# A change to a kernel

A Trainium2 kernel in raw Bass. Each change is traced through the code before it is run; then its result is given, and at the end why.

## The inputs

From the reference program:

~~~python
kernel_name = 'mk_decoder_preln_d1_seqx_r4_88b04d'
~~~

The reference program's inputs, by name, type and shape:

~~~text
x: float32 [4, 512, 256]
ctx_1024: float32 [4, 1601, 256]
L0_attn_wq: float32 [256, 256]
L0_attn_bq: float32 [256]
L0_attn_wk: float32 [256, 256]
L0_attn_bk: float32 [256]
L0_attn_wv: float32 [256, 256]
L0_attn_bv: float32 [256]
L0_attn_wo: float32 [256, 256]
L0_attn_bo: float32 [256]
L0_attn_gamma: float32 [256]
L0_attn_beta: float32 [256]
L0_xattn_Wq: float32 [256, 256]
L0_xattn_Wk: float32 [256, 256]
L0_xattn_Wv: float32 [256, 256]
L0_xattn_Wo: float32 [256, 256]
L0_ffn_gate_w: float32 [8, 256]
L0_ffn_w1: float32 [8, 256, 256]
L0_ffn_b1: float32 [8, 256]
L0_ffn_w2: float32 [8, 256, 256]
L0_ffn_b2: float32 [8, 256]
L0_ffn_w3: float32 [8, 256, 256]
L0_ffn_b3: float32 [8, 256]
L0_ffn_sw1: float32 [512, 256]
L0_ffn_sw2: float32 [512, 256]
L0_ffn_sw3: float32 [256, 512]
~~~

## The kernel

This version passes the check below. Parts that the changes do not touch are left out, as marked.

~~~python
from contextlib import nullcontext
import numpy as np
import concourse.bass as bass
from concourse import mybir
F32 = mybir.dt.float32
BF16 = mybir.dt.bfloat16
I32 = mybir.dt.int32
U32 = mybir.dt.uint32
ACT = mybir.ActivationFunctionType
ALU = mybir.AluOpType
AX = mybir.AxisListType
ds = bass.ds
P = 128
B, S, D = 4, 512, 256
SK = 1601
HEADS, HD = 16, 16
TOK = B * S
TILES = TOK // P
KC = D // P
SKP = 1664
XT = (SK + P - 1) // P
# ... lines 22 to 24 left out
ST = S // P
GROUPS = 16
PARTS = 3
# ... lines 28 to 30 left out
EXPERTS, HID, INNER = 8, 256, 512
# ... lines 32 to 38 left out
    def at(self, off, shape, dt=F32):
        n = int(np.prod(shape))
        w = n if dt != BF16 else (n + 1) // 2
        assert off + w <= self.words, (off, w, self.words)
        v = self.t[:, off:off + w]
        if dt != F32:
            v = v.bitcast(dt)
        if dt == BF16 and 2 * w != n:
            v = v[:, 0:n]
        if len(shape) > 1:
            names = [f"a{i}" for i in range(len(shape))]
            v = v.rearrange(f"p ({' '.join(names)}) -> p {' '.join(names)}", **dict(zip(names, shape)))
        return v, off + w
def build(nc, x, ctxT, w_self, bqk, bv, bo, gamma, beta, w_cross, wo_cross, gate, w13, b13, w2, b2, sw12, sw3,
# ... lines 53 to 63 left out
    arena = Arena(nc.alloc_sbuf_tensor("arena", [P, WORDS], F32), WORDS)
    xt, o = arena.at(0, (TILES, D))
    o_xn = o
    xn, o = arena.at(o, (TILES, D))
    xT, o = arena.at(o, (KC, TOK))
    ctxn = xT.rearrange("p c t -> p (c t)").rearrange("p (t d) -> p t d", d=D)
    cT, _ = arena.at(o_xn, (GROUPS, S))
# ... lines 71 to 86 left out
    lower, o = arena.at(o, (EXPERTS, EXPERTS))
    before, o = arena.at(o, (P,))
# ... lines 89 to 93 left out
    wox, _ = arena.at(o_w, (4, D))
# ... lines 95 to 99 left out
    base = o
    vself, o = arena.at(base, (TILES, 4, ST, HD))
    qx_s, o = arena.at(o, (2, HEADS, S), BF16)
    kx_s, o = arena.at(o, (2, HEADS, S), BF16)
    kraw, o = arena.at(o, (HEADS, S), BF16)
    o_p = max(o, base + GROUPS * XT * 64 + 8448)
    vcross, o = arena.at(base, (GROUPS, XT, 64))
# ... lines 107 to 113 stand in the diff
    parts, _ = arena.at(o_p, (4, PARTS, S), BF16)
    rest, _ = arena.at(o_p + 4 * PARTS * S // 2, (2, S))
    nmax, o = arena.at(o, (2, 16), BF16)
    cxT, _ = arena.at(o_p, (2, KC, P))
    assert o <= WORDS
    w13_sb, o = arena.at(base, (EXPERTS, KC, 2 * HID))
# ... lines 120 to 129 left out
    scaled, _ = arena.at(base, (2, TILES, D))
    act_h, o = arena.at(o, (2, INNER))
    hT, o = arena.at(o, (2, INNER))
    assert o <= WORDS, o
    lg, o = arena.at(o_w, (TILES, EXPERTS))
# ... lines 135 to 142 stand in the diff
    run_a, o = arena.at(o, (TILES, EXPERTS))
    run_b, o = arena.at(o, (TILES, EXPERTS))
    total, o = arena.at(o, (TILES, EXPERTS))
    place, o = arena.at(o, (TILES, EXPERTS))
    over, o = arena.at(o, (EXPERTS, TILES))
    n_tiles, o = arena.at(o, (EXPERTS,))
    first, o = arena.at(o, (EXPERTS,))
    last, o = arena.at(o, (EXPERTS,))
    prior, o = arena.at(o, (EXPERTS, EXPERTS))
# ... lines 152 to 158 left out
    weight, o = arena.at(o, (2, TILES))
    assert o <= base
    PS = nc.alloc_psum_tensor("psum", [P, 8, 512], F32)
    made = {}
    def sem(name):
        if name not in made:
            made[name] = nc.alloc_semaphore(name)
        return made[name]
    def bc(ap, shape):
        return ap.broadcast_to(shape)
    x_tiles = x.rearrange("(t p) d -> p t d", p=P)
    out_tiles = out.rearrange("(t p) d -> p t d", p=P)
    def sp_first_loads(sp):
        sp.dma_start(ident, ident_in).then_inc(sem("ident_in"), 16)
        for q in range(4):
            sp.dma_start(xt[:, 4 * q:4 * q + 4], x_tiles[:, 4 * q:4 * q + 4]).then_inc(sem(f"x_in{q}"), 16)
# ... lines 175 to 178 left out
        for dst, src in ((bo_bc, bo), (ga_bc, gamma), (be_bc, beta)):
            sp.dma_start(dst, src.broadcast_to((P, D))).then_inc(sem("w_self_in"), 16)
        sp.wait_ge(sem("constants"), 5)
        sp.dma_start(gate_sb[:, :, 0:EXPERTS], gate.rearrange("(c p) e -> p c e", p=P)).then_inc(sem("gate_in"), 16)
        sp.dma_start(lower, lower_in.rearrange("(o e) f -> o e f", o=1).broadcast_to((P, EXPERTS, EXPERTS))) \
            .then_inc(sem("gate_in"), 16)
        sp.dma_start(before, before_in).then_inc(sem("gate_in"), 16)
        sp.dma_start(steps, steps_in.broadcast_to((P, SLOT_TILES))).then_inc(sem("gate_in"), 16)
    W_SELF = 7 * 16
    def dve_norm(v, n, src, ready, finish):
        for q in range(5):
            if q < 4:
                for t in range(4 * q, 4 * q + 4):
                    ready(v, t)
                for t in range(4 * q, 4 * q + 4):
                    v.bn_stats(stats[:, t], src[:, t]).then_inc(sem("ln_stats"), 1)
# ... lines 195 to 203 left out
    def into(src, dst):
        def finish(v, tiles):
            for t in tiles:
                v.tensor_scalar(dst[:, t], src[:, t], mv[:, t, 0:1], rstd[:, t:t + 1], ALU.subtract,
                                ALU.mult).then_inc(sem("ln_out"), 1)
# ... lines 209 to 213 left out
    def pe_transpose(pe, turn):
        for i in range(8):
            q, c = i // 2, i % 2
            pe.wait_ge(sem("ln_out"), TILES * turn + 4 * q + 4)
            if i >= 4:
                pe.wait_ge(sem("xT"), 8 * turn + i - 3)
# ... lines 220 to 225 left out
    def act_turned(a, turn, i):
        q, c = i // 2, i % 2
        a.wait_ge(sem("xT_ps"), 8 * turn + i + 1)
        a.copy(xT[:, c, 512 * q:512 * q + 512], PS[:, i % 4, :]).then_inc(sem("xT"), 1)
# ... lines 230 to 232 left out
                act_std(a, n, q)
            if q >= 1:
                act_turned(a, turn, 2 * q - 2)
                act_turned(a, turn, 2 * q - 1)
# ... lines 237 to 243 stand in the diff
                if before:
                    before(pe, it, j)
                pe.wait_ge(sem("cut_rest"), it * len(jobs) + base + j + 1)
# ... lines 247 to 255 stand in the diff
                i = it * len(jobs) + base + j
                a.wait_ge(sem("cut_ps"), i + 1)
                a.wait_ge(sem(f"cut_sent{j % 4}"), it * (len(jobs) // 4 * LOT) + (base // 4 + j // 4 + 1) * LOT)
                a.activation(parts[:, j % 4, 0, 0:width], PS[:, j % 4, 0:width], ACT.Identity,
# ... lines 260 to 267 stand in the diff
        with times(v, its) as it:
            jobs = plan(it)
            for j, (_, _, width, bias, _) in enumerate(jobs):
                i = it * len(jobs) + base + j
                v.wait_ge(sem("cut_hi"), i + 1)
                v.scalar_tensor_tensor(rest[:, j % 2, 0:width], PS[:, j % 4, 0:width],
                                       0.0 if bias is None else bias, parts[:, j % 4, 0, 0:width], ALU.add,
                                       ALU.subtract).then_inc(sem("cut_rest"), 1)
                v.wait_ge(sem("cut_mid"), i + 1)
                v.tensor_tensor(parts[:, j % 4, 2, 0:width], rest[:, j % 2, 0:width], parts[:, j % 4, 1, 0:width],
                                ALU.subtract).then_inc(sem("cut_lo"), 1)
    def sp_split(sp, base, its, plan):
        if base == 0:
            for k in range(4):
                sp.sem_inc(sem(f"cut_sent{k}"), LOT)
        with times(sp, its) as it:
            jobs = plan(it)
            for j, (_, _, width, _, targets) in enumerate(jobs):
# ... lines 286 to 294 stand in the diff
            for w in range(2):
                rows = qk_self[ds(it, 1), w, :, half * P:half * P + P, :].rearrange("b s p t -> p (b s) t")
                jobs.append((lambda c, w=w, half=half: wqk[:, w, c, half * P:half * P + P],
                             lambda c: xT[:, c, ds(it * S, S)], S, bqk_sb[:, w, half:half + 1],
                             [(0, 64, rows[0:64]), (64, P, rows[64:P])]))
        return jobs
# ... lines 301 to 304 left out
    def plan_q(it):
        jobs = []
# ... lines 307 to 312 left out
    def plan_k(it):
        jobs = []
# ... lines 315 to 322 left out
    J_SELF, J_K, J_Q = 4 * B, 8 * B, 2 * B
    def pe_vself(pe):
        for t in range(TILES):
            bank, off = (t // 2) % 8, (t % 2) * D
            if t == 0:
                pe.wait_ge(sem("constants"), 1)
                pe.wait_ge(sem("cut_rest"), 4 + J_SELF)
# ... lines 330 to 335 left out
    def move_vself(e, copy, done, mine):
        for half in range(2):
            e.wait_ge(sem("vself_ps"), half + 1)
            for gh in (2 * mine, 2 * mine + 1):
                for g in range(4):
                    src = PS[32 * gh:32 * gh + 32, 4 * half:4 * half + 4, :].rearrange(
                        "p k (t j g d) -> p (k t) j g d", t=2, j=ST, g=4)[:, :, :, g]
                    dst = vself[32 * g:32 * g + 32, 8 * half:8 * half + 8, gh]
                    copy(dst, src).then_inc(done, 1)
    class Attention:
# ... lines 346 to 355 left out
        def s(self, name):
            return sem(f"{self.n}_{name}")
# ... lines 358 to 361 left out
                return kx_s[0:self.rows, gl // 4, 4 * (gl % 4) + gh, P * j:P * j + P]
            return kx_c[0:self.rows, gl % 2, gh, P * j:P * j + self.keys(j)]
        def queries(self, gl, gh):
            if self.selfa:
# ... lines 366 to 379 stand in the diff
                for r in range(6):
                    rows, part = slice(HD * r, HD * r + HD), of[r]
                    if self.selfa:
                        dst = kraw[rows] if w else qx_s[rows, k]
                        src = qk_self[ds(blk, 1), w, part].rearrange("b (c d) t -> (b d) c t", d=HD)
                    elif w == 0:
                        dst = qx_c[rows, k]
                        src = q_cross[ds(blk, 1), part].rearrange("b (g d) t -> (b d) g t", d=HD)
# ... lines 388 to 394 stand in the diff
            if eng is nc.gpsimd:
# ... lines 396 to 404 stand in the diff
                for r in range(6):
                    sp.dma_start(kraw[HD * r:HD * r + HD],
                                 qk_self[B - 1, 1, K_PART[r]].rearrange("(c d) t -> d c t", d=HD)) \
                        .then_inc(self.s("kraw"), 16)
        def pool(self, pool):
            with pool.Fori(0, self.its) as it:
                for gl in range(self.per):
                    pool.wait_ge(self.s("u_free"), it * self.per + gl + 1)
                    if self.selfa:
                        src = vself[:, ds(it * self.per + gl, 1)].rearrange("p a h j d -> p (a h) j d")
                        dst = vg[:, gl % 2, 0:ST, :, 0:HD].rearrange("p j h d -> p h j d")
                    else:
                        src = vcross[:, ds(it * self.per + gl, 1)].rearrange("p a j (h d) -> p (a j) h d", h=4)
                        dst = vg[:, gl % 2, :, :, 0:HD]
                    pool.sem_inc(sem("pool_turn"), 1)
                    if self.selfa:
                        pool.tensor_copy(dst, src).then_inc(self.s("values"), 1)
                    else:
                        pool.tensor_copy(dst[:, 0:XT - 1], src[:, 0:XT - 1]).then_inc(self.s("values"), 1)
                        pool.tensor_copy(dst[0:XLAST, XT - 1], src[0:XLAST, XT - 1]).then_inc(self.s("values"), 1)
        def pe(self, pe):
            if self.shifted:
                pe.sem_inc(self.s("rows_free"), 2)
            pe.sem_inc(self.s("weighed"), 2)
            with pe.Fori(0, self.its) as it:
                units = [(gl, j) for gl in range(self.per) for j in range(self.tiles)]
                first = it * len(units)
# ... lines 432 to 440 left out
        def scores(self, pe, it, u, lu, gl, j):
            if gl % self.block == 0 and j == 0:
                pe.wait_ge(self.s(f"loaded{gl // self.block}"), it * (16 * self.dmas) + 16 * self.dmas)
                if self.selfa:
                    pe.wait_ge(self.s("ordered"), it * 2 + gl // 4 + 2)
            for half in range(2):
                pe.wait_ge(self.s("exp"), u * 2 + half + 5 - self.since(2 * lu + half))
# ... lines 448 to 452 left out
            if gl % self.block == self.block - 1 and j == self.tiles - 1:
                pe.wait_ge(self.s("scores"), u * 2 + 2)
                pe.sem_inc(self.s("rows_free"), 1)
# ... lines 456 to 467 left out
        def act(self, a):
            a.sem_inc(self.s("exp"), 4)
            with a.Fori(0, self.its) as it:
                units = [(gl, j) for gl in range(self.per) for j in range(self.tiles)]
                for lu, (gl, j) in enumerate(units):
                    u = it * len(units) + lu
                    m = self.keys(j)
                    for half in range(2):
                        if half == 0:
                            a.wait_ge(self.s("weighed"), u + 1)
                        a.wait_ge(self.s("scores"), u * 2 + half + 1)
                        b0 = 2 * self.buffer(2 * lu + half)
                        a.activation(probs[0:m, lu % 2, 2 * half:2 * half + 2], PS[0:m, b0:b0 + 2, :],
                                     ACT.Exp, scale=SCALE).then_inc(self.s("exp"), 1)
        def dve(self, v):
# ... lines 483 to 491 stand in the diff
                    b = gl % 2
                    if self.selfa and gl % 4 == 1:
                        self.order(v, it * 2 + (gl // 4 + 1), (gl // 4 + 1) % 2)
                    v.wait_ge(self.s("weighed"), g * self.tiles + self.tiles + 2)
                    v.transpose(turned[:, b], PS[:, 6 + b, :]).then_inc(self.s("u_free"), 1)
                    v.wait_ge(self.s("u_free"), g + 3)
                    blocks = turned[:, b].rearrange("p (c e) -> p c e", e=32)
                    v.reciprocal(recip[:, b], blocks[:, :, HD]).then_inc(self.s("step"), 1)
                    v.tensor_reduce(low[:, ds(g, 1)], blocks[:, :, HD], AX.X, ALU.min).then_inc(self.s("step"), 1)
# ... lines 501 to 504 left out
                    if self.selfa:
                        dst = ctxn[:, ds(g, 1)].rearrange("p a (c e) -> p (a c) e", e=HD)
                        v.tensor_tensor(dst, blocks[:, :, 0:HD], r, ALU.mult).then_inc(self.s("step"), 1)
                    else:
                        dst = normed[:, b].rearrange("p (c e) -> p c e", e=32)[:, :, 0:HD]
                        v.tensor_tensor(dst, blocks[:, :, 0:HD], r, ALU.mult).then_inc(self.s("step"), 1)
# ... lines 511 to 515 left out
        def dve_check(self, v, n):
            v.wait_ge(self.s("step"), self.steps * GROUPS)
            if self.selfa:
                v.wait_ge(self.s("ordered"), B + 2)
            v.tensor_reduce(good[:, 0:1], low, AX.X, ALU.min).then_inc(sem(f"{n}_step"), 1)
            v.tensor_reduce(good[:, 1:2], high, AX.X, ALU.max).then_inc(sem(f"{n}_step"), 1)
            v.wait_ge(sem(f"{n}_step"), 2)
            v.tensor_scalar(good[:, 2:3], good[:, 0:1], DEN_LOW, None, ALU.is_ge).then_inc(sem(f"{n}_step"), 1)
            v.wait_ge(sem(f"{n}_step"), 3)
            v.scalar_tensor_tensor(good[:, 3:4], good[:, 1:2], DEN_HIGH, good[:, 2:3], ALU.is_le,
                                   ALU.mult).then_inc(sem(f"{n}_good"), 1)
# ... lines 527 to 531 left out
    class Maxima:
        def __init__(self, n, att):
            self.n, self.a = n, att
        def sp(self, sp):
            a = self.a
            with sp.Fori(0, a.its) as it:
                for k in range(a.per // a.block):
                    a.loads(sp, it, k, a.s("rows_free"))
                    for gl in range(k * a.block, (k + 1) * a.block):
                        g = it * a.per + gl
                        sp.wait_ge(a.s("max_read"), g * 16 + 16 + 2)
                        for gh in range(4):
                            if a.selfa:
                                for q in range(4):
                                    dst = m_self[ds(it * (a.per // 4) + k, 1)].rearrange(
                                        "b (qt q) (t r) -> b q r qt t", q=4, r=32)[:, q, :, :, 4 * (gl % 4) + gh]
                                    sp.dma_start(dst.rearrange("b r qt -> (b r) qt"),
                                                 nmax[32 * q:32 * q + 32, gl % 2, 4 * gh:4 * gh + 4]) \
                                        .then_inc(a.s(f"max_out{gl % 2}"), 16)
                            else:
                                dst = m_cross[ds(g, 1), gh].rearrange("b (qt p) -> (b p) qt", p=P)
                                sp.dma_start(dst, nmax[:, gl % 2, 4 * gh:4 * gh + 4]).then_inc(a.s(f"max_out{gl % 2}"), 16)
            per_group = 16 * (16 if a.selfa else 4)
            for p in range(2):
                sp.wait_ge(a.s(f"max_out{p}"), (GROUPS // 2 + 1) * per_group)
        def pe(self, pe):
            a = self.a
            pe.sem_inc(a.s("rows_free"), 2)
# ... lines 560 to 584 left out
                        pe.sem_inc(a.s("rows_free"), 1)
# ... lines 586 to 602 left out
    A_self, A_cross = Attention("sa", "self", 0), Attention("ca", "cross", 0)
# ... lines 604 to 628 left out
                    eng.sem_inc(mx_.a.s("ordered"), 1)
# ... lines 630 to 657 left out
    def act_out_self(a):
        for t in range(TILES):
# ... lines 660 to 662 left out
            a.copy(cxT[:, t % 2], PS[:, t % 2, 0:D].rearrange("p (c t) -> p c t", c=KC)).then_inc(sem("so_cxT"), 1)
# ... lines 664 to 666 left out
    def dve_out_self(v):
        def ready(v, t):
# ... lines 669 to 671 left out
            v.tensor_tensor(xn[:, t], xn[:, t], PS[:, 2 + t % 2, 0:D], ALU.add).then_inc(sem("so_y"), 1)
# ... lines 673 to 683 left out
    def pe_values(pe, pair):
        pe.wait_ge(sem("w_cross_in"), 16 * 5)
        for i in range(2 * XT):
# ... lines 687 to 690 left out
            if pair or i >= 4:
                pe.wait_ge(sem("vx_out"), 2 * XT * pair + i - 3)
# ... lines 693 to 695 left out
            mm.then_inc(sem("vx_ps"), 1)
    def act_values(a, pair):
        for i in range(2 * XT):
            b, jt = i // XT, i % XT
            m = P if jt < XT - 1 else XLAST
            a.wait_ge(sem("vx_ps"), 2 * XT * pair + i + 1)
            a.copy(vcross[0:m, 8 * pair + 4 * b:8 * pair + 4 * b + 4, jt, :],
                   PS[0:m, 4 + i % 4, 0:D].rearrange("p (h d) -> p h d", h=4)).then_inc(sem("vx_out"), 1)
    def pool_cross_loads(pool):
# ... lines 705 to 707 left out
        wo_rows = wo_cross.rearrange("(a g d) n -> g d a n", g=4, d=HD)
        for g in range(4):
            pool.dma_start(wox[32 * g:32 * g + HD], wo_rows[g]).then_inc(sem("w_cross_in"), 16)
        for b in range(B):
# ... lines 712 to 718 stand in the diff
            b = t // 4
            if t >= 4:
                pe.wait_ge(sem("x2"), t - 3)
            for hg in range(4):
# ... lines 723 to 725 left out
    def dve_out_cross(v, t):
        v.wait_ge(sem("co_ps"), t + 1)
        v.tensor_tensor(xt[:, t], xt[:, t], PS[:, t % 4, 0:D], ALU.add).then_inc(sem("x2"), 1)
        if t % 4 == 3:
            v.wait_ge(sem("x2"), t + 1)
    def moe_loads(pool):
# ... lines 732 to 734 left out
        pool.dma_start(b13_sb, b13.rearrange("(o e) n -> o e n", o=1).broadcast_to((P, EXPERTS, 2 * HID))) \
            .then_inc(sem("experts_in"), 16)
        pool.dma_start(b2_sb, b2.rearrange("(o e) n -> o e n", o=1).broadcast_to((P, EXPERTS, D))) \
            .then_inc(sem("experts_in"), 16)
    def pool_scatter(pool):
        pool.wait_ge(sem("slots"), 1)
# ... lines 741 to 747 stand in the diff
        for e in range(EXPERTS):
            if e == 0:
                pool.wait_ge(sem("scattered"), 16 * 2 * TILES)
            pool.dma_start(w13_sb[:, e], w13[e].rearrange("(c p) n -> p c n", p=P)).then_inc(sem("experts_in"), 16)
# ... lines 752 to 763 left out
    def dve_gathered(v, t):
        v.wait_ge(sem(f"gathered{t % 4}"), 32 * (t // 4) + 32)
        v.tensor_tensor(scaled[:, 0, t], scaled[:, 0, t], scaled[:, 1, t], ALU.add).then_inc(sem("pair"), 1)
        v.wait_ge(sem("pair"), t + 1)
        v.tensor_tensor(xt[:, t], xt[:, t], scaled[:, 0, t], ALU.add).then_inc(sem("final"), 1)
    def pe_route(pe):
        pe.wait_ge(sem("gate_in"), 64)
        pe.wait_ge(sem("xT"), 24)
        for c in range(KC):
            for q in range(4):
                mm = pe.matmul(PS[32 * q:32 * q + 32, 7, :], gate_sb[:, c, :],
                               xT[:, c].rearrange("p (t q r) -> p t q r", q=4, r=32)[:, :, q, :], start=c == 0,
# ... lines 776 to 782 stand in the diff
    def dve_route(v):
        E = EXPERTS
        st = [0]
        tile_starts = tstarts
        def done(ins):
            st[0] += 1
            ins.then_inc(sem("route"), 1)
# ... lines 790 to 795 stand in the diff
        done(v.tensor_reduce(mx, logits, AX.X, ALU.max))
        done(v.tensor_tensor(lg, logits, bc(mx.unsqueeze(2), (P, TILES, E)), ALU.subtract))
        v.wait_ge(sem("route_exp"), 1)
# ... lines 799 to 820 stand in the diff
            v.tensor_tensor(dst[:, step:], src[:, step:], src[:, 0:TILES - step], ALU.add).then_inc(sem("route"), 1)
            st[0] += 2
            v.wait_ge(sem("route"), st[0])
            src = dst
        full = src[:, TILES - 1, :]
        done(v.tensor_tensor(over, bc(full.unsqueeze(2), (P, E, TILES)), bc(tile_starts.unsqueeze(1), (P, E, TILES)),
                             ALU.is_gt))
        done(v.tensor_reduce(n_tiles, over, AX.X, ALU.add))
# ... lines 829 to 836 stand in the diff
        done(v.tensor_reduce(slot_f, pick, AX.X, ALU.add))
        v.tensor_copy(slot, slot_f).then_inc(sem("slots"), 1)
# ... lines 839 to 856 stand in the diff
        def up(t):
            if t >= 2:
                pe.wait_ge(sem("sh_z"), t - 1)
            for h in range(2):
                for c in range(KC):
                    mm = pe.matmul(PS[:, 2 * (t % 2) + h, :], xT[:, c, P * t:P * t + P],
                                   sw12_sb[:, c, 512 * h:512 * h + 512], start=c == 0, stop=c == KC - 1)
            mm.then_inc(sem("sh_up"), 1)
        def turn(t):
            pe.wait_ge(sem("sh_z"), t + 1)
            for k in range(4):
                mm = pe.transpose(PS[:, 4 + t % 2, P * k:P * k + P], act_h[:, t % 2, P * k:P * k + P], ident)
# ... lines 869 to 874 stand in the diff
                mm = pe.matmul(PS[:, 6 + t % 2, 0:D], hT[:, t % 2, P * k:P * k + P], sw3_sb[:, k, :], start=k == 0,
                               stop=k == 3)
            mm.then_inc(sem("sh_down"), 1)
        a, b = part[0], part[-1] + 1
        for t in range(a, b + 2):
            if t < b:
                up(t)
            if between and t == a + 1:
                between(pe)
            if a + 1 <= t <= b:
# ... lines 885 to 915 stand in the diff
            step(i, i % U)
        n = (SLOT_TILES - lead) // U
        with eng.Fori(0, n) as it:
            for k in range(U):
# ... lines 920 to 924 left out
    def pe_experts(pe):
        pe.wait_ge(sem("experts_in"), 16 * (2 * EXPERTS + 2))
        pe.wait_ge(sem("expert_ids"), 1)
        pe.wait_ge(sem("sh_y"), TILES // 2)
        pe.sem_inc(sem("ex_up"), 2)
        pe.sem_inc(sem("ex_tr"), 2)
        pe.sem_inc(sem("ex_down"), 2)
        pe.sem_inc(sem("ex_xin"), 4)
# ... lines 933 to 966 left out
    def act_experts(a):
        a.sem_inc(sem("ex_hT"), 2)
        a.sem_inc(sem("ex_xsT"), 2)
        def step(i, k):
            if stage(i, 0):
                a.wait_ge(sem("ex_xin"), i + 5)
                a.wait_ge(sem("ex_up"), i + 1)
                a.copy(xsT[:, k % 2], PS[:, 6 + k % 2, 0:D]).then_inc(sem("ex_xsT"), 1)
            if stage(i, 1):
# ... lines 976 to 978 left out
                a.activation(act_h[:, b % 2, 0:HID], h13[:, b, 0:HID], ACT.Silu).then_inc(sem("ex_silu"), 1)
            if stage(i, 2):
# ... lines 981 to 983 left out
                a.copy(hT[:, b % 2, 0:HID], PS[:, 2 + b % 2, 0:HID]).then_inc(sem("ex_hT"), 1)
        pipeline(a, 2, step)
    def dve_experts(v):
        v.wait_ge(sem("expert_ids"), 1)
        v.wait_ge(sem("experts_in"), 32)
        v.sem_inc(sem("ex_h"), 2)
        v.sem_inc(sem("ex_x2"), 2)
        def step(i, k):
            if stage(i, 1):
# ... lines 993 to 996 left out
                v.tensor_tensor(h13[:, b], PS[:, b % 2, :], b13_sb[:, ds(e, 1)].rearrange("p a n -> p (a n)"),
                                ALU.add).then_inc(sem("ex_h"), 1)
            if stage(i, 3):
# ... lines 1000 to 1002 left out
                v.tensor_tensor(x2[:, b], PS[:, 4 + b % 2, 0:D], b2_sb[:, ds(e, 1)].rearrange("p a n -> p (a n)"),
                                ALU.add).then_inc(sem("ex_x2"), 1)
        pipeline(v, 3, step)
    def pool_experts(pool):
        pool.sem_inc(sem("ex_prod"), 4)
# ... lines 1008 to 1014 left out
    def sp_experts(sp):
        for k in range(U):
            sp.sem_inc(sem(f"y_sent{k}"), 16)
# ... lines 1018 to 1032 left out
    with nc.allow_non_contiguous_dma(reason="minus the maxima: single values, on the general path only"), \
            nc.Block() as block:
        @block.sync
        def _(sp):
            sp_first_loads(sp)
            sp_split(sp, 0, B, plan_self)
            wait_sent(sp, J_SELF)
            A_self.sp(sp)
            redo(sp, "sp", "self", "scheck")
            sp_split(sp, J_SELF, 1, plan_k)
            sp_split(sp, J_SELF + J_K // 2, 2, plan_q)
# ... lines 1044 to 1050 stand in the diff
                sp.wait_ge(sem("final"), t + 1)
                sp.dma_start(out_tiles[:, t], xt[:, t]).then_inc(sem("out_sent"), 16)
            sp.wait_ge(sem("out_sent"), 16 * TILES)
        @block.gpsimd
        def _(pool):
# ... lines 1056 to 1061 left out
            pool.wait_ge(sem("xT"), 8)
            pool.wait_ge(sem("ln_out"), TILES)
            pool.tensor_tensor(xn, xn, bc(bo_bc.unsqueeze(1), (P, TILES, D)), ALU.add).then_inc(sem("biased"), 1)
            pool.tensor_tensor(xt, xt, bc(be_bc.unsqueeze(1), (P, TILES, D)), ALU.add).then_inc(sem("biased"), 1)
            pool.wait_ge(sem("vself_a"), 16)
            pool.wait_ge(sem("vself_b"), 16)
            A_self.pool(pool)
            pool.wait_ge(sem("constants"), 5)
            for k in range(10):
                pool.dma_start(x_slots.rearrange("(k p r) d -> k p (r d)", k=10, p=P)[k],
# ... lines 1072 to 1077 stand in the diff
            moe_loads(pool)
            pool_scatter(pool)
            pool_experts(pool)
            pool_gather(pool)
        @block.vector
        def _(v):
            for att in (A_self, A_cross):
# ... lines 1085 to 1090 stand in the diff
            redo(v, "dve", "self", "scheck")
            dve_out_self(v)
            dve_norm(v, 2, xt, lambda v, t: v.wait_ge(sem("x1"), t + 1), into(xt, xn))
            dve_split(v, J_SELF, 1, plan_k)
            dve_split(v, J_SELF + J_K // 2, 2, plan_q)
            dve_split(v, J_SELF + J_K // 2 + J_Q, 1, lambda it: plan_k(it + 1))
            v.wait_ge(sem("slots_zero"), 16 * 10)
            A_cross.dve(v)
            A_cross.dve_check(v, "ccheck")
# ... lines 1100 to 1110 stand in the diff
            act_norm(a, 0, 0)
            a.wait_ge(sem("w_self_in"), W_SELF)
            act_split(a, 0, B, plan_self)
            move_vself(a, lambda d, s_: a.copy(d, s_), sem("vself_b"), 1)
            A_self.act(a)
# ... lines 1116 to 1118 left out
            for q in range(4):
                act_std(a, 2, q)
            act_split(a, J_SELF, 1, plan_k)
            act_transpose(a, 1)
# ... lines 1123 to 1133 stand in the diff
        def _(pe):
            for att in (A_self, A_cross):
                pe.sem_inc(att.s("rows_free"), 2)
            pe.wait_ge(sem("ident_in"), 16)
            pe_transpose(pe, 0)
            pe.wait_ge(sem("w_self_in"), W_SELF)
            pe.wait_ge(sem("xT"), 8)
# ... lines 1141 to 1145 left out
            A_self.pe_check(pe, "scheck")
            redo(pe, "pe", "self", "scheck")
            pe.wait_ge(A_self.s("step"), A_self.steps * GROUPS)
            pe_out_self(pe)
            pe.wait_ge(sem("so_y"), TILES)
            pe_values(pe, 0)
# ... lines 1152 to 1163 stand in the diff
            pe.wait_ge(A_cross.s("step"), A_cross.steps * GROUPS)
            pe_out_cross(pe)
            pe.wait_ge(sem("x2"), TILES)
            pe_transpose(pe, 2)
            pe_route(pe)
            pe_shared(pe, FIRST, pe_count)
# ... lines 1170 to 1210 left out
~~~

## The check

Each version is built for the chip and then run in the instruction-level simulator with its race detector on. The run must end, and the outputs must be finite and agree with the reference within bounds. A version can fail by a data race, a semaphore race, a deadlock, NaN or inf, wrong values, a read of memory that it has not written, or a refusal by the build. The simulator fills memory that was never written with NaN and refuses most reads of bytes that still belong to an earlier tile.

## Change 1, to the kernel above

~~~diff
--- before.py
+++ after.py
@@ -107,7 +107,7 @@
     o_kx = o
     kx_c, o = arena.at(o, (2, 4, SK + 1), BF16)
     qx_c, o = arena.at(o, (2, 4, S), BF16)
-    ctx_sb, oc = arena.at(o_kx, (2, KC, SK))
+    ctx_sb, oc = arena.at(o_kx, (2, KC, SK + 1))
     assert max(o, oc) <= o_p
     probs, o = arena.at(o_p, (2, 4, S))
     vg, o = arena.at(o, (2, XT, 4, 32))
@@ -135,8 +135,7 @@
     mx, o = arena.at(o, (TILES,))
     sc, o = arena.at(o, (TILES, EXPERTS))
     ssum, o = arena.at(o, (TILES,))
-    gt, _ = arena.at(base + EXPERTS * KC * 2 * HID, (TILES, EXPERTS * EXPERTS))
-    eq, _ = arena.at(base + EXPERTS * KC * 2 * HID + 1024, (TILES, EXPERTS * EXPERTS))
+    ahead, o = arena.at(o, (TILES, EXPERTS, EXPERTS))
     rank, o = arena.at(o, (TILES, EXPERTS))
     sel, o = arena.at(o, (TILES, EXPERTS))
     sel_k, o = arena.at(o, (2, TILES, EXPERTS))
@@ -237,7 +236,7 @@
     def times(eng, its):
         return eng.Fori(0, its) if its > 1 else nullcontext(0)
     LOT = 2 * 16
-    def pe_split(pe, base, its, plan, before=None, after=None):
+    def pe_split(pe, base, its, plan, before=None):
         with times(pe, its) as it:
             jobs = plan(it)
             for j, (w, cols, width, bias, _) in enumerate(jobs):
@@ -247,9 +246,7 @@
                 for c in range(KC):
                     mm = pe.matmul(PS[:, j % 4, 0:width], w(c), cols(c), start=c == 0, stop=c == KC - 1)
                 mm.then_inc(sem("cut_ps"), 1)
-                if after:
-                    after(pe, it, j)
-    def act_split(a, base, its, plan, after=None):
+    def act_split(a, base, its, plan):
         with times(a, its) as it:
             jobs = plan(it)
             for j, (_, _, width, bias, targets) in enumerate(jobs):
@@ -260,8 +257,6 @@
                              bias=0.0 if bias is None else bias).then_inc(sem("cut_hi"), 1)
                 a.wait_ge(sem("cut_rest"), i + 5)
                 a.copy(parts[:, j % 4, 1, 0:width], rest[:, j % 2, 0:width]).then_inc(sem("cut_mid"), 1)
-                if after:
-                    after(a, it, j)
     def dve_split(v, base, its, plan):
         if base == 0:
             v.sem_inc(sem("cut_rest"), 4)
@@ -286,9 +281,9 @@
                 sp.wait_ge(sem("cut_lo"), it * len(jobs) + base + j + 1)
                 for p0, p1, dst in targets:
                     sp.dma_start(dst, parts[p0:p1, j % 4, :, 0:width]).then_inc(sem(f"cut_sent{j % 4}"), 16)
-    def wait_sent(sp, jobs):
+    def wait_sent(eng, jobs):
         for k in range(4):
-            sp.wait_ge(sem(f"cut_sent{k}"), (jobs // 4 + 1) * LOT)
+            eng.wait_ge(sem(f"cut_sent{k}"), (jobs // 4 + 1) * LOT)
     def plan_self(it):
         jobs = []
         for half in range(KC):
@@ -366,14 +361,15 @@
                 t0 = P * (gl % 4) + 32 * gh
                 return qx_s[0:self.rows, gl // 4, :, t0:t0 + 32]
             return qx_c[0:self.rows, gl % 2, gh, :]
-        def loads(self, sp, it, k, rows_free):
+        def loads(self, sp, it, k, rows_free, loaded=None):
+            loaded = loaded or self.s(f"loaded{k}")
             blocks = self.per // self.block
             blk = it * blocks + k
             sp.wait_ge(rows_free, blk + 1)
             if self.shifted:
                 src = m_self[ds(blk, 1)] if self.selfa else m_cross[ds(blk, 1)]
                 dst = (qx_s if self.selfa else qx_c)[ROWS:ROWS + 1, k]
-                sp.dma_start(dst, src).then_inc(self.s(f"loaded{k}"), 16)
+                sp.dma_start(dst, src).then_inc(loaded, 16)
             for w, of in ((0, Q_PART), (1, K_PART)):
                 if w and self.selfa:
                     sp.wait_ge(self.s("ordered"), blk + 1)
@@ -388,7 +384,7 @@
                     else:
                         dst = kx_c[rows, k, :, 0:SK]
                         src = k_cross[ds(blk, 1), part, :, 0:SK].rearrange("b (g d) t -> (b d) g t", d=HD)
-                    sp.dma_start(dst, src).then_inc(self.s("kraw") if w and self.selfa else self.s(f"loaded{k}"), 16)
+                    sp.dma_start(dst, src).then_inc(self.s("kraw") if w and self.selfa else loaded, 16)
         def order(self, eng, blk, k):
             eng.wait_ge(self.s("kraw"), blk * 96 + 96)
             eng.wait_ge(self.s("rows_free"), blk + 1)
@@ -396,9 +392,16 @@
                 eng.sem_inc(sem("pool_turn"), 1)
             eng.tensor_copy(kx_s[0:ROWS, k].rearrange("p h (c r) -> p c h r", r=32),
                             kraw[0:ROWS].rearrange("p c (h r) -> p c h r", r=32)).then_inc(self.s("ordered"), 1)
-        def sp(self, sp):
-            with sp.Fori(0, self.its) as it:
-                for k in range(self.per // self.block):
+        def order_first(self, v):
+            v.sem_inc(self.s("ordered"), 1)
+            self.order(v, 0, 0)
+        def sp(self, sp, first=True):
+            blocks = self.per // self.block
+            if not first:
+                for k in range(1, blocks):
+                    self.loads(sp, 0, k, self.s("rows_free"))
+            with sp.Fori(0 if first else 1, self.its) as it:
+                for k in range(blocks):
                     self.loads(sp, it, k, self.s("rows_free"))
             if self.selfa:
                 sp.wait_ge(self.s("ordered"), B + 1)
@@ -483,9 +486,8 @@
             if self.shifted:
                 v.sem_inc(self.s("u_free"), 2)
             n = self.steps
-            if self.selfa:
-                v.sem_inc(self.s("ordered"), 1)
-                self.order(v, 0, 0)
+            if self.selfa and self.shifted:
+                self.order_first(v)
             with v.Fori(0, self.its) as it:
                 for gl in range(self.per):
                     g = it * self.per + gl
@@ -712,7 +714,7 @@
             if b >= 2:
                 pool.wait_ge(sem("vx_ps"), XT * (b - 1))
                 pool.wait_ge(sem("cut_ps"), J_SELF + 8 * (b - 1))
-            pool.dma_start(ctx_sb[:, b % 2], ctxT[b].rearrange("(c p) k -> p c k", p=P)) \
+            pool.dma_start(ctx_sb[:, b % 2, :, 0:SK], ctxT[b].rearrange("(c p) k -> p c k", p=P)) \
                 .then_inc(sem(f"ctx_in{b % 2}"), 16)
     def pe_out_cross(pe):
         for t in range(TILES):
@@ -741,7 +743,7 @@
         pool.wait_ge(sem("slots_zero"), 16 * 10)
         for t in range(TILES):
             for k in range(2):
-                pool.wait_ge(sem("scaled"), 2 * t + k + 1)
+                pool.wait_ge(sem(f"scaled_{k}"), t + 1)
                 pool.indirect_dma_start(x_slots, bass.IndirectOffsetOnAxis(ap=slot[:, k, t:t + 1], axis=0),
                                         scaled[:, k, t, :], None, bounds_check=SLOT_TILES * P - 1) \
                     .then_inc(sem("scattered"), 16)
@@ -776,7 +778,7 @@
                                stop=c == KC - 1)
         mm.then_inc(sem("route_ps"), 1)
     def pe_count(pe):
-        pe.wait_ge(sem("route"), 11)
+        pe.wait_ge(sem("route"), 8)
         s_ = sel.rearrange("p t e -> p (t e)")
         pe.matmul(PS[:, 6, 0:P], before, s_, start=True, stop=True)
         pe.matmul(PS[:, 6, P:2 * P], ones, s_, start=True, stop=True).then_inc(sem("route_ps"), 1)
@@ -790,6 +792,7 @@
             v.wait_ge(sem("route"), st[0])
         v.wait_ge(sem("gate_in"), 64)
         v.tensor_scalar(tstarts, steps[:, 0:TILES], float(P), None, ALU.mult).then_inc(sem("route_gt"), 1)
+        v.memset(ahead, 0.0).then_inc(sem("route_gt"), 1)
         v.wait_ge(sem("route_ps"), 1)
         done(v.transpose(turned[:, 0], PS[:, 7, :]))
         logits = turned[:, 0].rearrange("p (t e) -> p t e", e=32)[:, :, 0:E]
@@ -799,22 +802,24 @@
         done(v.tensor_reduce(ssum, sc, AX.X, ALU.add))
         done(v.reciprocal(ssum, ssum))
         done(v.tensor_tensor(sc, sc, bc(ssum.unsqueeze(2), (P, TILES, E)), ALU.mult))
-        gt4 = gt.rearrange("p t (e f) -> p t e f", f=E)
-        eq4 = eq.rearrange("p t (e f) -> p t e f", f=E)
+        v.wait_ge(sem("route_gt"), 2)
         for e in range(E):
-            me = bc(sc[:, :, e:e + 1], (P, TILES, E))
-            v.tensor_tensor(gt4[:, :, e, :], sc, me, ALU.is_gt).then_inc(sem("route_gt"), 1)
-            v.tensor_tensor(eq4[:, :, e, :], sc, me, ALU.is_equal).then_inc(sem("route_gt"), 1)
-        v.wait_ge(sem("route_gt"), 2 * E + 1)
-        done(v.tensor_tensor(eq, eq, bc(lower.rearrange("p e f -> p (e f)").unsqueeze(1), (P, TILES, E * E)),
-                             ALU.mult))
-        done(v.tensor_tensor(gt, gt, eq, ALU.add))
-        done(v.tensor_reduce(rank, gt4, AX.X, ALU.add))
+            if e > 0:
+                v.tensor_tensor(ahead[:, :, e, 0:e], sc[:, :, 0:e], bc(sc[:, :, e:e + 1], (P, TILES, e)), ALU.is_ge) \
+                    .then_inc(sem("route_gt"), 1)
+            if e < E - 1:
+                v.tensor_tensor(ahead[:, :, e, e + 1:], sc[:, :, e + 1:], bc(sc[:, :, e:e + 1], (P, TILES, E - 1 - e)),
+                                ALU.is_gt).then_inc(sem("route_gt"), 1)
+        dve_up(v, 0)
+        v.wait_ge(sem("route_gt"), 2 * E)
+        done(v.tensor_reduce(rank, ahead, AX.X, ALU.add))
         done(v.tensor_scalar(sel, rank, 1.5, None, ALU.is_lt))
+        dve_up(v, 1)
         for k in range(2):
             done(v.tensor_scalar(sel_k[:, k], rank, float(k), None, ALU.is_equal))
         v.wait_ge(sem("route_ps"), 2)
         done(v.tensor_copy(total, PS[:, 6, P:2 * P].rearrange("p (t e) -> p t e", e=E)))
+        done(v.tensor_copy(place, PS[:, 6, 0:P].rearrange("p (t e) -> p t e", e=E)))
         src = total
         for step, dst in ((1, run_a), (2, run_b), (4, run_a), (8, run_b)):
             v.tensor_copy(dst[:, 0:step], src[:, 0:step]).then_inc(sem("route"), 1)
@@ -829,8 +834,8 @@
         done(v.tensor_tensor(prior, lower, bc(n_tiles.unsqueeze(1), (P, E, E)), ALU.mult))
         done(v.tensor_reduce(first, prior, AX.X, ALU.add))
         done(v.tensor_tensor(last, first, n_tiles, ALU.add))
-        done(v.tensor_tensor(place, src, total, ALU.subtract))
-        done(v.tensor_tensor(place, place, PS[:, 6, 0:P].rearrange("p (t e) -> p t e", e=E), ALU.add))
+        done(v.tensor_tensor(place, place, src, ALU.add))
+        done(v.tensor_tensor(place, place, total, ALU.subtract))
         done(v.scalar_tensor_tensor(place, bc(first.unsqueeze(1), (P, TILES, E)), float(P), place, ALU.mult, ALU.add))
         for k in range(2):
             done(v.tensor_tensor(pick[:, k], sel_k[:, k], place, ALU.mult))
@@ -839,18 +844,26 @@
         for k in range(2):
             done(v.tensor_tensor(pick[:, k], sel_k[:, k], sc, ALU.mult))
         done(v.tensor_reduce(weight, pick, AX.X, ALU.add))
+        v.sem_inc(sem("weights"), 1)
+        dve_up(v, 2)
+        dve_down(v, 0)
         for t in range(TILES):
-            for k in range(2):
-                v.tensor_scalar(scaled[:, k, t], xn[:, t], weight[:, k, t:t + 1], None, ALU.mult) \
-                    .then_inc(sem("scaled"), 1)
+            v.tensor_scalar(scaled[:, 0, t], xn[:, t], weight[:, 0, t:t + 1], None, ALU.mult) \
+                .then_inc(sem("scaled_0"), 1)
         done(v.tensor_tensor(passed, bc(last.unsqueeze(1), (P, SLOT_TILES, E)), bc(steps.unsqueeze(2), (P, SLOT_TILES, E)),
                              ALU.is_le))
         done(v.tensor_reduce(expert_f, passed, AX.X, ALU.add))
         done(v.tensor_scalar(expert_f, expert_f, float(E - 1), None, ALU.min))
         v.tensor_copy(expert, expert_f).then_inc(sem("expert_ids"), 1)
+        dve_up(v, 3)
+        dve_down(v, 1)
     def act_route(a):
         a.wait_ge(sem("route"), 3)
         a.activation(sc, lg, ACT.Exp).then_inc(sem("route_exp"), 1)
+    def act_scaled(a):
+        a.wait_ge(sem("weights"), 1)
+        for t in range(TILES):
+            a.activation(scaled[:, 1, t], xn[:, t], ACT.Copy, scale=weight[:, 1, t:t + 1]).then_inc(sem("scaled_1"), 1)
     FIRST, SECOND = range(0, TILES // 2), range(TILES // 2, TILES)
     def pe_shared(pe, part, between=None):
         pe.wait_ge(sem("shared_in"), 32)
@@ -869,6 +882,8 @@
             mm.then_inc(sem("sh_tr"), 1)
         def down(t):
             pe.wait_ge(sem("sh_zT"), t + 1)
+            if t == 0:
+                pe.wait_ge(sem("route"), 12)
             if t >= 2:
                 pe.wait_ge(sem("sh_y"), t - 1)
             for k in range(4):
@@ -885,31 +900,47 @@
                 turn(t - 1)
             if t >= a + 2:
                 down(t - 2)
-    def act_shared(a, part):
+    def act_gate(a, t):
+        a.wait_ge(sem("sh_up"), t + 1)
+        if t >= 2:
+            a.wait_ge(sem("sh_tr"), t - 1)
+        a.activation(act_h[:, t % 2], PS[:, 2 * (t % 2), :], ACT.Silu).then_inc(sem("sh_silu"), 1)
+    def act_hidden(a, t):
+        a.wait_ge(sem("sh_tr"), t + 1)
+        if t >= 2:
+            a.wait_ge(sem("sh_down"), t - 1)
+        a.copy(hT[:, t % 2, 0:INNER], PS[:, 4 + t % 2, :]).then_inc(sem("sh_zT"), 1)
+    def act_shared(a, part, between=None):
         lo, hi = part[0], part[-1] + 1
         for t in range(lo, hi + 1):
             if t < hi:
-                a.wait_ge(sem("sh_up"), t + 1)
-                if t >= 2:
-                    a.wait_ge(sem("sh_tr"), t - 1)
-                a.activation(act_h[:, t % 2], PS[:, 2 * (t % 2), :], ACT.Silu).then_inc(sem("sh_silu"), 1)
-            if t >= lo + 1:
-                k = t - 1
-                a.wait_ge(sem("sh_tr"), k + 1)
-                if k >= 2:
-                    a.wait_ge(sem("sh_down"), k - 1)
-                a.copy(hT[:, k % 2, 0:INNER], PS[:, 4 + k % 2, :]).then_inc(sem("sh_zT"), 1)
-    def dve_shared(v, part, after=None):
-        lo, hi = part[0], part[-1] + 1
-        for t in range(lo, hi + 2):
-            if t < hi:
-                v.wait_ge(sem("sh_silu"), t + 1)
-                v.tensor_tensor(act_h[:, t % 2], act_h[:, t % 2], PS[:, 2 * (t % 2) + 1, :], ALU.mult) \
-                    .then_inc(sem("sh_z"), 1)
-            if t >= lo + 2:
-                k = t - 2
-                v.wait_ge(sem("sh_down"), k + 1)
-                v.tensor_tensor(xt[:, k], xt[:, k], PS[:, 6 + k % 2, 0:D], ALU.add).then_inc(sem("sh_y"), 1)
+                act_gate(a, t)
+            if t > lo:
+                act_hidden(a, t - 1)
+            if between and t == lo + 2:
+                between(a)
+    def dve_up(v, t):
+        v.wait_ge(sem("sh_silu"), t + 1)
+        v.tensor_tensor(act_h[:, t % 2], act_h[:, t % 2], PS[:, 2 * (t % 2) + 1, :], ALU.mult).then_inc(sem("sh_z"), 1)
+    def dve_down(v, t):
+        v.wait_ge(sem("sh_down"), t + 1)
+        v.tensor_tensor(xt[:, t], xt[:, t], PS[:, 6 + t % 2, 0:D], ALU.add).then_inc(sem("sh_y"), 1)
+    def dve_shared_first(v):
+        for t in range(4, TILES // 2 + 2):
+            if t < TILES // 2:
+                dve_up(v, t)
+            dve_down(v, t - 2)
+    def dve_shared_second(v):
+        half = TILES // 2
+        for i in range(half + 2):
+            if i < half:
+                dve_up(v, half + i)
+            if i >= 2:
+                dve_down(v, half + i - 2)
+            for t in (2 * i - 2, 2 * i - 1):
+                if 0 <= t < min(TILES, half + i - 1):
+                    dve_gathered(v, t)
+        dve_gathered(v, TILES - 1)
     U = 4
     def pipeline(eng, lead, step):
         for i in range(lead):
@@ -1044,7 +1075,7 @@
             sp_split(sp, J_SELF + J_K // 2 + J_Q, 1, lambda it: plan_k(it + 1))
             wait_sent(sp, J_SELF + J_K + J_Q)
             sp.wait_ge(sem("vx_ps"), B * XT)
-            A_cross.sp(sp)
+            A_cross.sp(sp, first=False)
             redo(sp, "sp", "cross", "ccheck")
             sp_experts(sp)
             for t in range(TILES):
@@ -1072,6 +1103,10 @@
                                normed.rearrange("p a n -> p (a n)")).then_inc(sem("slots_zero"), 16)
             redo(pool, "pool", "self", "scheck")
             pool_cross_loads(pool)
+            wait_sent(pool, J_SELF + J_K // 2 + J_Q)
+            pool.wait_ge(sem("cut_ps"), J_SELF + J_K // 2 + J_Q + 8)
+            pool.wait_ge(sem("vx_ps"), B * XT)
+            A_cross.loads(pool, 0, 0, A_cross.s("rows_free"), sem("ca_first"))
             pool.wait_ge(sem("vx_out"), B * XT)
             A_cross.pool(pool)
             redo(pool, "pool", "cross", "ccheck")
@@ -1085,6 +1120,7 @@
                 v.sem_inc(att.s("u_free"), 2)
             dve_norm(v, 0, xt, lambda v, t: v.wait_ge(sem(f"x_in{t // 4}"), 16), into(xt, xn))
             dve_split(v, 0, B, plan_self)
+            A_self.order_first(v)
             move_vself(v, lambda d, a: v.tensor_copy(d, a), sem("vself_a"), 0)
             A_self.dve(v)
             A_self.dve_check(v, "scheck")
@@ -1100,11 +1136,9 @@
             redo(v, "dve", "cross", "ccheck")
             dve_norm(v, 3, xt, dve_out_cross, into(xt, xn))
             dve_route(v)
-            dve_shared(v, FIRST)
+            dve_shared_first(v)
             dve_experts(v)
-            dve_shared(v, SECOND)
-            for t in range(TILES):
-                dve_gathered(v, t)
+            dve_shared_second(v)
         @block.scalar
         def _(a):
             a.wait_ge(sem("constants"), 2)
@@ -1123,11 +1157,12 @@
             act_split(a, J_SELF + J_K // 2, 2, plan_q)
             act_values(a, 1)
             act_split(a, J_SELF + J_K // 2 + J_Q, 1, lambda it: plan_k(it + 1))
+            wait_sent(a, J_SELF + J_K + J_Q)
             A_cross.act(a)
             redo(a, "act", "cross", "ccheck")
             act_norm(a, 3, 2)
             act_route(a)
-            act_shared(a, FIRST)
+            act_shared(a, FIRST, act_scaled)
             act_experts(a)
             act_shared(a, SECOND)
         @block.tensor
@@ -1152,12 +1187,14 @@
             pe_split(pe, J_SELF, 1, plan_k)
             pe.wait_ge(sem("cut_rest"), 4 + J_SELF + J_K // 2)
             pe_transpose(pe, 1)
-            pe.wait_ge(sem("xT"), 16)
-            pe_split(pe, J_SELF + J_K // 2, 2, plan_q)
+            pe_split(pe, J_SELF + J_K // 2, 2, plan_q, before=lambda pe, it, j:
+                     pe.wait_ge(sem("xT"), 13 + j))
             pe_values(pe, 1)
             pe_split(pe, J_SELF + J_K // 2 + J_Q, 1, lambda it: plan_k(it + 1))
             pe.wait_ge(sem("cut_rest"), 4 + J_SELF + J_K + J_Q)
             pe.wait_ge(sem("vx_out"), B * XT)
+            pe.wait_ge(sem("ca_first"), 16 * A_cross.dmas)
+            pe.sem_inc(A_cross.s("loaded0"), 16 * A_cross.dmas)
             A_cross.pe(pe)
             A_cross.pe_check(pe, "ccheck")
             redo(pe, "pe", "cross", "ccheck")
~~~

### Trace

1. Hunks in order.
- `ctx_sb` becomes (2, KC, SK+1); only columns 0:SK are loaded.
- `gt`/`eq` (above `base`) give way to `ahead`, 1024 words in the router area that starts at `o_w`.
- `pe_split`/`act_split` lose `after`; `wait_sent` takes any engine.
- `loads` gets an optional `loaded` semaphore; `order_first` is split out; `sp(first=False)` skips block 0.
- The scatter waits on `scaled_0`/`scaled_1`; `pe_count` waits for route 8.
- `dve_route` has new ranking, copies `place` early, and interleaves `dve_up`/`dve_down`; `act_scaled` is new.
- `down(0)` waits for route 12; the shared-expert helpers are split and `dve_shared_second` interleaves gathers.
- Pool loads cross block 0 under `ca_first`; DVE calls `order_first` early; ACT gets `wait_sent`; PE's `plan_q` gets `before`, and PE increments `loaded0`.

2. Space. `ctx_sb` is 2·2·1602 = 6408 words; `kx_c` is 2·4·1602/2 = 6408, at the same `o_kx`. Each half is 3204 words, so `ctx_sb[:, b]` is exactly `kx_c[:, b]`, and `qx_c` lies beyond both. `o_p` is at least base+24576 (4096+8192+8192+4096); `qx_c` ends at base+13312+8456 = base+21768. The assert holds. `ahead` adds 1024 words before `assert o <= base`; the size of the weights area is left out, so that total cannot be formed.

3. Can `memset(ahead)` hit weights still being read? `wox` sits at `o_w`. DVE has passed `dve_out_cross`, which waited for `co_ps` 16, and PE matmuls complete in program order, as the Trainium skill's TensorE page states. All earlier weight reads by PE are finished.

4. Ranking. `route_gt`: tstarts 1, memset 2, then 7 `is_ge` (e=1..7) and 7 `is_gt` (e=0..6) make 16 = 2E. `wait_ge(route_gt, 2)` orders the memset before the partial writes. The diagonal stays 0. Ties count only f<e, the role `lower` had. The operands are same-start SBUF slices, legal on DVE, and e=1 is a width of one.

5. Route counts. transpose 1, mx 2, lg 3 (matches `act_route`), ssum 4, reciprocal 5, sc 6, rank 7, sel 8. `pe_count` at 8 sees `sel`. The old constant 11 lay after the old sel (10), so it was one later than needed. Then sel_k 9 and 10, total 11, place 12. `down(0)` writes bank 6 after 12, when both DVE reads of bank 6 are done; bank 7 was read at 1. `place + src - total` is the same integer sum as before.

6. Does the interleave deadlock? PE: up(0), up(1), count (route 8), turn(0) (sh_z 1), up(2) (sh_z 1), turn(1) (sh_z 2), down(0) (sh_zT 1, route 12). DVE: up(0) needs sh_silu 1, from ACT's gate(0). sel gives 8. up(1) needs sh_silu 2; gate(1) waits only for sh_up 2, issued before the count. Then route_ps 2, place, weights. up(2) needs sh_silu 3: gate(2) waits for sh_up 3 and sh_tr 1, both reached. dve_down(0) needs down(0), which needs hidden(0); ACT runs that at t=1. ACT's `act_scaled` comes after hidden(1), which needs sh_tr 2, hence dve_up(1), before weights. No cycle. dve_up(3) needs gate(3) (sh_tr 2), after `act_scaled`, whose wait was met earlier. Middle trip t=5: PE up(5) needs sh_z 4, and down(3) needs sh_y 2; both are in DVE's past. `dve_shared_first` covers up 4..7 and down 2..7, so sh_y ends at 8, what `pe_experts` waits for.

7. `v.sem_inc(sem("weights"), 1)` is a sequencer increment; the PSUM page warns that such an increment does not signal completion. It follows `done(v.tensor_reduce(weight...))`, and `done` waits on route, so the weight has landed. ACT reads `xn`, normalised by the same DVE earlier, and writes `scaled[:, 1]`, disjoint from DVE's half. `ACT.Copy` with a [P,1] scale and an immediate bias is a form the ScalarE page allows. Pool waits for t+1 on each semaphore, so w13's load over that area, which waits for `scattered`, follows both.

8. `dve_shared_second`: i=1 gathers 0,1; i=2: 2,3; i=5: 8,9 (limit 12, down(8) issued at i=2); i=7: 12,13 (limit 14, down(13) just issued); i=8: 14 only (limit 15); i=9 none; then 15. All sixteen run once and in order, so `pair` t+1 fits. Is xt[:,13] read stale right after down(13)? The xt add waits for `pair`, incremented by a DVE op behind down(13) in a strict FIFO. Closed. `pool_gather`'s waits are left out; were one on sh_y 16, gather(0) would stall DVE.

9. `order_first` before `move_vself`: it needs kraw 96 and rows_free 1. SP loads kraw after `wait_sent(J_SELF)` and `ordered` 1, which DVE's own `sem_inc` gives; PE gives rows_free 2 at its start. None depends on `move_vself`. The shifted path keeps its call.

10. Pool's block 0. `wait_sent` of 40 jobs asks for 11·32 = 352 per slot: 32 initial plus ten jobs of 32. Could job 11 on a slot fill the count early? ACT rewrites `parts` only once that slot's earlier jobs are fully sent, so no. This covers `q_cross` and `k_cross` from the first `plan_k`. `cut_ps` 48 means eight jobs of the second `plan_k`; the ctx refill waits (`J_SELF + 8 * (b - 1)`) place eight jobs per batch, so batch 2's reads of `ctx_sb[:, 0]` are over, and `vx_ps` 52 covers the value matmuls. `ctx_sb[:, 1]`, perhaps still read for batch 3, is not touched, by step 2.

11. `loaded0`: PE waits `ca_first` for 16·dmas, then increments. SP's first DMA to `loaded0` is it=1, needing rows_free 3, which PE gives only after scoring block 0. No two increments compete, and no overwrite races. SP loads k=1 statically, then Fori from 1.

12. With block 0 early, `probs` (o_p, 4096 words) could overwrite `parts` while the last lots are sent. ACT's `wait_sent(a, 56)` asks for 480 per slot before `A_cross.act`, and `rest` readers precede `cut_lo`. `vg` starts at o_p+4096, past both (3072+1024). PE's scores still follow cut_rest 60 and vx_out.

13. `before` waits xT 13+j: job j writes bank j%4, whose last transpose is i=4+j, evacuated at xT 8+4+j+1 = 13+j. The columns read: batches 0 and 1 need 12; if j names the batch, the need is 10, 12, 14, 16, all within 13..16. The second trip follows 16.

14. The riskiest new access is Pool's write of `kx_c[:, 0]` over `ctx_sb`, closed by `cut_ps` 48, `vx_ps` 52 and the padding to SK+1. What remains open is the unseen room for `ahead` and unseen gather waits; no printed line shows a fault, so the forecast is a pass.

Verdict before the run: it passes the check (chance of passing: 82 in 100).

### Result

The version passed the check.

## Why change 1 passed

A near version failed with a data race:

~~~text
RaceCondition: Single-core race (core 0)
WRITE(arena) without proper synchronization with prior op READ(arena) that updates cut_sent0 to 464, but this WRITE only waited on cut_sent0 >= 448. The prior op is SDMA packets on HWDGE queue of SP (qSPDynamicHW) engines 0,1,2,3,4,5,6,7,8,9,10,11,12,13,14,15 (#174 on engine 0).
Prior Instruction I-1308 :  SP DMACopy wait:S[cut_lo]>=53 out=[dt.bfloat16@k_cross_set+4472832:[[1664, 64], [106496, 3], [1, 401]]] in=[dt.bfloat16@arena_set+90662:[[105800, 64], [512, 3], [1, 401]]] queue=qSPDynamicHW mode=Copy oob_is_err=True cce_op=AluOpType.bypass single_packet=False ant_dge_precooked=False  update:S[cut_sent0]+=16
[cut]
~~~

From that version to this one (the hunks that bear on the fault; 9 others are left out):

~~~diff
--- before.py
+++ after.py
@@ -1154,4 +1158,5 @@
             act_values(a, 1)
             act_split(a, J_SELF + J_K // 2 + J_Q, 1, lambda it: plan_k(it + 1))
+            wait_sent(a, J_SELF + J_K + J_Q)
             A_cross.act(a)
             redo(a, "act", "cross", "ccheck")
~~~

The change could most easily have broken where `probs` reuses `o_p`, the words of `parts`. The first half of `probs[:, 0]` covers words 0–1023, and slot 0 of `parts` covers 0–767. In the old kernel SP loaded cross block 0 only after `wait_sent(sp, J_SELF + J_K + J_Q)`, so `loaded0`, then the scores, then ACT's Exp all followed the last send. Pool now loads block 0 after `wait_sent(pool, J_SELF + J_K // 2 + J_Q)`, 352 per slot; its other waits, on `cut_ps`, `vx_ps` and `rows_free`, count no sends, so that chain is gone.

`wait_sent(a, J_SELF + J_K + J_Q)` before `A_cross.act(a)` restores it: (56 // 4 + 1) · 32 = 480.

The near version lacked this line. Its message names the SP copy waiting on `S[cut_lo]>=53`, job 52 on slot 0, whose first send takes `cut_sent0` to 464. The writer had seen only 448 = (52 // 4 + 1) · 32, which is ACT's own `act_split` wait for job 52. The message is cut before the writer; likely it is ACT's first Exp into `probs`. The deciding rule, on the DMA page and as the message applies it to this pair, is that a value of its semaphore short of the full completion count does not show a copy finished. A simulator pass does not settle the chip.

The trace in hindsight. The forecast was right. Step 12 decided it: it found `probs` over `parts` and closed it with 480 per slot, the very line the near version lacked.

Step 13 has one false phrase: "all within 13..16". Of the needs 10, 12, 14, 16, two lie below 13; the waits 13, 14, 15, 16 meet each.

Step 14 ranked Pool's `kx_c` write as riskiest; the near run shows the `probs` overlap broke.

Steps 2 (room for `ahead`), 8 (waits in `pool_gather`), 11 (`rows_free` 3, from an unprinted block count) and 13 (`plan_q`) rested on left-out lines. The pass settles the space and shows no stall in the simulated run.

To carry over. When a load moves to another queue with a weaker wait, list every buffer reuse that the old load's wait ordered indirectly, and check that each later writer of that memory is still ordered after the DMAs reading it, as ACT is here by its wait for their full completion count.
